# A change to a kernel

A Trainium2 kernel in raw Bass. Each change is traced through the code before it is run; then its result is given, and at the end why.

## The inputs

From the reference program:

~~~python
kernel_name = 'mk_vit_tower_cls_d2_tok_img1024_r4_af2195'
~~~

The reference program's inputs, by name, type and shape:

~~~text
x: float32 [32, 3, 96, 96]
cls_tok: float32 [1, 1, 256]
L0_tok_W: float32 [768, 256]
L0_tok_b: float32 [256]
L0_attn_Wq: float32 [256, 256]
L0_attn_bq: float32 [256]
L0_attn_Wk: float32 [256, 256]
L0_attn_bk: float32 [256]
L0_attn_Wv: float32 [256, 256]
L0_attn_bv: float32 [256]
L0_attn_dist_emb: float32 [511, 16]
L0_attn_Wo: float32 [256, 256]
L0_attn_bo: float32 [256]
L0_attn_ln_gamma: float32 [256]
L0_attn_ln_beta: float32 [256]
L0_ffn_ln1_g: float32 [256]
L0_ffn_ln1_b: float32 [256]
L0_ffn_ln2_g: float32 [256]
L0_ffn_ln2_b: float32 [256]
L0_ffn_Wq: float32 [256, 256]
L0_ffn_bq: float32 [256]
L0_ffn_Wk: float32 [256, 256]
L0_ffn_bk: float32 [256]
L0_ffn_Wv: float32 [256, 256]
L0_ffn_bv: float32 [256]
L0_ffn_Wo: float32 [256, 256]
L0_ffn_bo: float32 [256]
L0_ffn_Wr: float32 [256, 8]
L0_ffn_br: float32 [8]
L0_ffn_e_w1: float32 [8, 256, 1024]
L0_ffn_e_b1: float32 [8, 1024]
L0_ffn_e_w2: float32 [8, 1024, 256]
L0_ffn_e_b2: float32 [8, 256]
L1_attn_Wq: float32 [256, 256]
L1_attn_bq: float32 [256]
L1_attn_Wk: float32 [256, 256]
L1_attn_bk: float32 [256]
L1_attn_Wv: float32 [256, 256]
L1_attn_bv: float32 [256]
L1_attn_Wo: float32 [256, 256]
L1_attn_bo: float32 [256]
L1_attn_m: float32 [16]
L1_ffn_qw: float32 [256, 256]
L1_ffn_qb: float32 [256]
L1_ffn_kw: float32 [256, 64]
L1_ffn_kb: float32 [64]
L1_ffn_vw: float32 [256, 64]
L1_ffn_vb: float32 [64]
L1_ffn_ow: float32 [256, 256]
L1_ffn_ob: float32 [256]
L1_ffn_gate_w: float32 [256, 8]
L1_ffn_w1: float32 [8, 256, 512]
L1_ffn_w2: float32 [8, 512, 256]
L1_ffn_norm1_w: float32 [256]
L1_ffn_norm2_w: float32 [256]
~~~

## The kernel

This version passes the check below. Parts that the changes do not touch are left out, as marked.

~~~python
from contextlib import ExitStack
import numpy as np
import concourse.bass as bass
from concourse import mybir
F32 = mybir.dt.float32
I32, U32 = mybir.dt.int32, mybir.dt.uint32
ALU = mybir.AluOpType
ACT = mybir.ActivationFunctionType
AX = mybir.AxisListType
IMAGES, PER = 32, 3
GROUPS = -(-IMAGES // PER)
PATCH, SIDE = 16, 6
SEQ = SIDE * SIDE + 1
TOK = PER * SEQ
E, HEADS, HD = 256, 16, 16
CT = E // 128
# ... lines 17 to 24 left out
EXPERTS = 8
# ... lines 26 to 39 left out
COLS = ["a_bq", "a_bk", "a_bv", "f_g1", "f_b1", "f_g2", "f_b2", "f_bq", "f_bk", "f_bv",
        "g_qb", "g_kb", "g_vb", "l_m"]
MATS = ["a_Wq", "a_Wk", "a_Wv", "a_Wo", "f_Wq", "f_Wk", "f_Wv", "f_Wo", "l_Wq", "l_Wk", "l_Wv",
        "l_Wo", "g_Wq", "g_Wk", "g_Wv", "g_Wo"]
def build_tower(nc, A):
    ctx = ExitStack()
    with ctx:
        def sb(name, shape, dtype=F32):
            return ctx.enter_context(nc.sbuf_tensor("sb_" + name, shape, dtype))
        def sem(name):
            return ctx.enter_context(nc.semaphore(name))
        bank = [ctx.enter_context(nc.psum_tensor(f"bank{i}", [128, 512], F32)) for i in range(8)]
# ... lines 52 to 57 left out
        before = sb("before", [TOK, TOK])
# ... lines 59 to 89 left out
        LOGITS = sb("LOGITS", [TOK, GROUPS, EXPERTS])
# ... lines 91 to 103 left out
        w_dn = [sb(f"w_dn{i}", [128, F0 // 128 * E]) for i in range(2)]
        up3, dn3 = (H_all, SRC_all[:, F1 * CT:]), (SRC_all, SRC_all)
        mid_flat = sb("mid", [128, 2 * REL * HEADS + 2 * HS])
        mid = mid_flat[:, 0:F0 // 128 * TILE].rearrange("p (f t) -> p f t", t=TILE)
        X_dram = nc.dram_tensor("X_dram", [GROUPS * TOK + TILE, E], F32, kind="Internal").ap()
        SUM_dram = nc.dram_tensor("SUM_dram", [GROUPS * TOK + TILE, E], F32, kind="Internal").ap()
        LIST_dram = [nc.dram_tensor(f"LIST_dram{i}", [EXPERTS * SLOTS[i], 2], F32, kind="Internal").ap()
                     for i in range(2)]
        rel_scratch = {n: nc.dram_tensor("scratch_" + n, [2, TOK, REL * HEADS], F32, kind="Internal").ap()
                       for n in ("q", "k")}
        def of_group(t, g, width=E):
            return t[:, bass.ds(g * width, width)]
        DVE_LINKS = {"rel": 10, "causal": 7, "gqa": 8}
# ... lines 117 to 126 stand in the diff
                    xin=[TOK, E], h0=[TOK, E], res=[TOK, E], hold=[TOK, E], work=[TOK, E], work2=[TOK, E],
                    xT=[128, CT, TOK], qT=[128, CT, TOK], kT=[128, CT, TOK], qM=[128, CT, PER, TOK],
                    kB=[128, CT, TOK, HC], vB=[TOK, PER, E], sc=[TOK, HS], pr=[TOK, HS],
                    mx=[TOK, HEADS], sm=[TOK, HEADS], pT=[128, CHUNKS, TOK], cx=[SEQ, PER, E],
                    cT=[128, CT, TOK], st=[TOK, 6], mv=[TOK, 2], va=[TOK, 2], rs=[TOK, 2],
                    st2=[TOK, 6], mv2=[TOK, 2], va2=[TOK, 1], rs2=[TOK, 1]).items():
                L[n] = sb(f"{tag}_{n}", shape)
            L["x3"] = L["pT"][:].rearrange("p t q -> p (t q)").rearrange("p (c j r k) -> p c j (r k)", c=CT, j=PER, r=HPC)
            for n in ("x3", "xin", "xT_psum", "xT", "qk_psum", "v_psum", "qT", "kT", "qM", "kB", "vB", "s_psum",
                      "shifted", "exped", "probs", "pT_psum", "pT", "c_psum", "cx", "cT_psum", "cT", "o_psum",
                      "stat", "rstd", "stat2", "rstd2", "in2", "bias_in", "done", "dve", "pool"):
                if (tag, n) not in (("rel", "in2"), ("causal", "qT")):
                    L["s_" + n] = sem(f"{tag}_{n}")
            return L
        a1 = attention("rel", bank[0:4])
        a2 = attention("causal", bank[4:8])
# ... lines 143 to 149 stand in the diff
        y_flat = a1["qM"][:].rearrange("p c j t -> p (c j t)")
        y_sum, y_rows = y_flat[:, 0:E], y_flat[:, E:2 * E]
        patches = SRC_all[:, 0:PK * TOK].rearrange("p (k t) -> p k t", t=TOK)
        qe = mid_flat[0:TOK, 0:2 * REL * HEADS].rearrange("p (i r) -> p i r", i=2)
        relb = mid_flat[0:TOK, 2 * REL * HEADS:2 * REL * HEADS + 2 * HS].rearrange("p (i r) -> p i r", i=2)
        nT = sb("nT", [128, CT, TOK])
        gT = sb("gT", [128, CT, TOK])
        ln = dict(b=bank[0:4])
        kb_flat = a1["kB"][:].rearrange("p c t h -> p (c t h)")
        ln.update(xin=a1["xin"], hold=a1["hold"], xT=a1["xT"], q=a1["vB"], qT=a1["qT"], cT=a1["cT"],
                           sq=a1["sc"][:, 0:2 * E].rearrange("p (i e) -> p i e", i=2),
                           km=kb_flat[0:TOK, 0:PER * E].rearrange("p (j e) -> p j e", j=PER),
                           kv=kb_flat[:, PER * E:2 * PER * E].rearrange("p (c j d) -> p c j d", c=CT, j=PER))
# ... lines 163 to 165 left out
        for n in ("stat", "rstd", "xin", "xT_psum", "xT", "qkv_psum", "qkv", "squares", "norm2", "norm", "qn",
# ... lines 167 to 180 left out
        s_nT_psum = sem("s_nT_psum")
# ... lines 182 to 185 left out
        s_gT_psum = sem("s_gT_psum")
# ... lines 187 to 299 left out
        def load_expert(eng, M, e, b):
            up, down = (A["e_w1"], A["e_w2"]) if M is m0 else (A["g_w1"], A["g_w2"])
            for dst, src in ((up_of(M, b)[:, 0:CT * M["width"]], up), (down_of(M, b)[:, 0:M["nf"] * E], down)):
                eng.dma_start(dst, src[bass.ds(e, 1)].rearrange("o p n -> p (o n)")).then_inc(s_weights[b], 16)
# ... lines 304 to 309 left out
        def _(sp):
            def load(pairs, done):
                for dst, src in pairs:
                    sp.dma_start(dst, src).then_inc(done, 16)
            def send_relative(n):
                for i, way in enumerate(("q", "k")):
                    sp.wait_ge(s_qe, 6 * n + 3 * i + 3)
                    dst = rel_scratch[way][0]
                    sp.dma_start(dst, qe[:, i, :]).then_inc(s_qe_out[i], 16)
                for i, way in enumerate(("q", "k")):
                    sp.wait_ge(s_qe_out[i], 16 * (n + 1))
                    src = rel_scratch[way]
                    wide = REL * HEADS
                    for j in range(PER):
                        at = src.offset + j * SEQ * wide + (SEQ - 1) * HEADS
# ... lines 325 to 328 left out
                        dst = relb[j * SEQ:(j + 1) * SEQ, i, :]
                        if way == "k":
                            dst = dst.rearrange("p (r h) -> p r h", h=HEADS)
                        sp.dma_start(dst, bass.AP(tensor=src.tensor, offset=at, ap=ap)).then_inc(s_rel_in, 16)
            def relative_block(n, last=False):
                if not last:
                    sp.wait_ge(s_tok, n + 1)
                    at = bass.ds(n + 1, 1)
                    sp.dma_start(patches, A["xT"][at].rearrange("o p k t -> p (o k) t")).then_inc(s_patch, 16)
                send_relative(n)
            sp.dma_start(patches, A["xT"][0]).then_inc(s_patch, 16)
# ... lines 340 to 367 left out
            sp.dma_start(groups_of(H, 0, 1), sum_rows(0, 1)).then_inc(s_back[0], 16)
            sp.dma_start(groups_of(H, 1, GROUPS), sum_rows(1, GROUPS)).then_inc(s_back[1], 16)
            load_expert(sp, m1, 0, 0)
            load_expert(sp, m1, 1, 1)
            lists(m1)
            for k, (lo, hi) in enumerate(SPANS):
                sp.dma_start(groups_of(SRC, lo, hi), sum_rows(lo, hi)).then_inc(s_back[2 + k], 16)
            for lo, hi in SPANS:
                sp.wait_ge(s_fin, hi)
                sp.dma_start(A["out"][:, lo * E:hi * E], H[:, lo * E:hi * E]).then_inc(s_out, 16)
            sp.wait_ge(s_out, 16 * len(SPANS))
        @block.tensor
        def _(pe):
# ... lines 381 to 387 stand in the diff
                pe.wait_ge(L["s_xT"], L["at"] + n + 1)
                for w, dst in (("q", L["b"][1]), ("k", L["b"][2])):
                    for m in range(CT):
                        for c in range(CT):
                            last = nc.tensor.matmul(dst[:, m * TOK:(m + 1) * TOK],
                                                    mat(f"{p}_W{w}", c, m * 128, (m + 1) * 128), L["xT"][:, c, :],
                                                    start=(c == 0), stop=(c == CT - 1))
                last.then_inc(L["s_qk_psum"], 1)
            def project_values(L, n, p):
                pe.wait_ge(L["s_x3"], L["at"] + n + 1)
                for j in range(PER):
                    dst = (L["b"][0][0:TOK, j * E:(j + 1) * E] if j < 2 else L["b"][3][0:TOK, 0:E])
                    for c in range(CT):
                        last = nc.tensor.matmul(dst, L["x3"][:, c, j, :], mat(f"{p}_Wv", c), start=(c == 0), stop=(c == CT - 1))
                last.then_inc(L["s_v_psum"], 1)
            def scores(L, n):
                pe.wait_ge(L["s_qM"], L["at"] + n + 1)
                for c in range(CT):
                    pe.wait_ge(L["s_kB"], CT * (L["at"] + n) + c + 1)
                    for b, (lo, hi) in enumerate(((0, K0), (K0, SEQ))):
                        dst = L["b"][1 + b][0:TOK, 0:(hi - lo) * HEADS].rearrange("p (k h) -> p k h", h=HEADS)
                        for j in range(PER):
                            last = nc.tensor.matmul(dst[:, :, c * HC:(c + 1) * HC], L["qM"][:, c, j, :],
# ... lines 411 to 414 left out
            def transpose_probs(L, n):
                pe.wait_ge(L["s_probs"], L["at"] + n + 1)
                for t in range(CHUNKS):
                    w = min(HPC * SEQ, HS - t * HPC * SEQ)
                    dst = L["b"][0 if t < 3 else 3][0:w, (t % 3) * TOK:(t % 3 + 1) * TOK]
                    last = nc.tensor.transpose(dst, L["pr"][:, t * HPC * SEQ:t * HPC * SEQ + w], ident[0:TOK, 0:TOK])
                last.then_inc(L["s_pT_psum"], 1)
            def contexts(L, n):
                pe.wait_ge(L["s_pT"], L["at"] + n + 1)
                for j in range(PER):
                    dst = L["b"][1][0:SEQ, j * E:(j + 1) * E] if j < 2 else L["b"][2][0:SEQ, 0:E]
                    for t in range(CHUNKS):
                        h = min(HPC, HEADS - t * HPC)
                        at = t * HPC * HD
                        last = nc.tensor.matmul(dst[:, at:at + h * HD],
# ... lines 430 to 442 left out
            def output(L, n, p):
                pe.wait_ge(L["s_cT"], L["at"] + n + 1)
                for c in range(CT):
                    last = nc.tensor.matmul(L["b"][3][0:TOK, 0:E], L["cT"][:, c, :], mat(f"{p}_Wo", c),
                                            start=(c == 0), stop=(c == CT - 1))
                last.then_inc(L["s_o_psum"], 1)
# ... lines 449 to 456 left out
            def distances(n):
                for i, (x, table) in enumerate(((a1["qT"], relq), (a1["kT"], relk))):
                    for part in range(3):
                        u = 3 * i + part
                        lo, hi = REL_CUTS[part], REL_CUTS[part + 1]
                        if u == 0:
                            pe.wait_ge(a1["s_qT"], n + 1)
                        if u == 1:
                            pe.wait_ge(a1["s_kT"], CT * (n + 1))
                        if u >= 2:
                            pe.wait_ge(s_qe, 6 * n + u - 1)
                        dst = a1["b"][1 + u % 2][0:TOK, 0:(hi - lo) * HEADS]
                        dst = dst.rearrange("p (r h) -> p r h", h=HEADS)
                        for c in range(CT):
                            last = nc.tensor.matmul(dst[:, :, c * HC:(c + 1) * HC], x[:, c, :],
# ... lines 472 to 481 stand in the diff
                pe.wait_ge(s_T, n + 1)
                for c in range(CT):
                    last = nc.tensor.matmul(logits_psum, dstT[:, c, :], w[:, c, :],
                                            start=(c == 0), stop=(c == CT - 1))
                last.then_inc(s_logit, 1)
            def rank(M, part):
                lo, hi = PARTS[part]
                pe.wait_ge(M["s_chosen"], part + 1)
                def flat(x):
                    return x[:, lo:hi, :].rearrange("p g e -> p (g e)")
                dst = bank[0][0:TOK, lo * EXPERTS:hi * EXPERTS]
                nc.tensor.matmul(dst, before[:, :], flat(tmp8[1]), start=True, stop=False)
                last = nc.tensor.matmul(dst, ones[:, :], flat(tmp8[2]), start=False, stop=True)
                if part:
                    dst = bank[0][0:TOK, hi * EXPERTS:(hi + 1) * EXPERTS]
                    nc.tensor.matmul(dst, ones[:, :], flat(tmp8[1]), start=True, stop=False)
                    last = nc.tensor.matmul(dst, ones[:, :], flat(tmp8[2]), start=False, stop=True)
                last.then_inc(M["s_rank_psum"], 1)
            def first_layer(n, causal=True, last=False):
# ... lines 501 to 505 left out
                project_values(a1, n, "a")
                if causal:
                    project(a2, m, "f")
                    project_values(a2, m, "f")
                    scores(a2, m)
                pe.wait_ge(s_qe, 6 * n + 6)
                scores(a1, n)
                if not last:
                    embed(n + 1)
                if causal:
                    transpose_probs(a2, m)
                    contexts(a2, m)
                    transpose_ctx(a2, m)
                transpose_probs(a1, n)
                if causal:
                    output(a2, m, "f")
                contexts(a1, n)
                if not last:
# ... lines 524 to 530 stand in the diff
                if causal:
                    router(logits0_psum, m, s_nT, nT, wr0, s_log)
            pe.wait_ge(s_wtok, 16)
            embed(0, first=True)
            pe.wait_ge(s_const, 16 * N_CONST)
            transpose_in(a1, 0)
            project(a1, 0, "a")
            first_layer(0, causal=False)
            pe.wait_ge(s_rest, 16 * N_REST)
            with pe.Fori(1, GROUPS - 1) as n:
                first_layer(n)
            first_layer(GROUPS - 1, last=True)
            m = GROUPS - 1
            transpose_in(a2, m)
            project(a2, m, "f")
            rank(m0, 0)
            project_values(a2, m, "f")
            scores(a2, m)
            transpose_probs(a2, m)
# ... lines 550 to 556 stand in the diff
                pe.wait_ge(M["s_plan"], 1)
                def down(u, f, b):
                    pe.wait_ge(M["s_act"], RING + u * nf + f + 1)
                    return nc.tensor.matmul(bank[5][:, 0:E], mid[:, f, :], down_of(M, b)[:, f * E:(f + 1) * E],
                                            start=(f == 0), stop=(f == nf - 1))
                def tail(u, b):
                    down(u, nf - 2, b)
                    down(u, nf - 1, b).then_inc(M["s_down"], 1)
                def tile(i, b, e, t, parity, u):
                    pe.wait_ge(M["s_x_rows"], 16 * (u + 1))
                    carry_pe(bank[4])
                    pe.wait_ge(M["s_x_T"], u + 1)
                    carry_pe(bank[4])
                    for c in range(CT):
                        last = nc.tensor.transpose(bank[4][:, c * TILE:(c + 1) * TILE],
# ... lines 572 to 577 left out
                    for f in range(nf):
                        pe.wait_ge(M["s_act"], RING + u * nf + f - 3)
                        for c in range(CT):
                            at = c * width + f * 128
                            last = nc.tensor.matmul(bank[f % RING][:, 0:TILE], up_of(M, b)[:, at:at + 128], x_T[:, c, :],
# ... lines 583 to 594 left out
            def cos_block_1(n, first=False):
                if not first:
                    pe.wait_ge(ln["s_done"], n)
                pe.wait_ge(ln["s_xin"], n + 1)
                for c in range(CT):
                    last = nc.tensor.transpose(ln["b"][0][:, c * TOK:(c + 1) * TOK], ln["xin"][:, c * 128:(c + 1) * 128],
                                               ident[0:TOK, 0:TOK])
                last.then_inc(ln["s_xT_psum"], 1)
            def cos_block_2(n):
                pe.wait_ge(ln["s_xT"], n + 1)
                for i, w in enumerate("qkv"):
                    for c in range(CT):
                        last = nc.tensor.matmul(ln["b"][1 + i][0:TOK, 0:E], ln["xT"][:, c, :], mat(f"l_W{w}", c),
# ... lines 608 to 621 left out
                last.then_inc(ln["s_kv_psum"], 1)
            def cos_block_4(n):
                pe.wait_ge(ln["s_qT"], n + 1)
                pe.wait_ge(ln["s_kv"], n + 1)
                for c in range(CT):
                    for j in range(PER):
                        at = c * TOK + j * SEQ
                        last = nc.tensor.matmul(ln["b"][3][:, at:at + SEQ], ln["kv"][:, c, j, :],
                                                ln["qT"][:, c, j * SEQ:(j + 1) * SEQ], start=True, stop=True)
                last.then_inc(ln["s_cT_psum"], 1)
            def cos_block_5(n):
                pe.wait_ge(ln["s_cT"], n + 1)
                for c in range(CT):
# ... lines 635 to 669 stand in the diff
            cos_block_2(0)
            second_layer(0, gqa=False)
            with pe.Fori(1, GROUPS - 1) as n:
                second_layer(n)
# ... lines 674 to 686 stand in the diff
        @block.scalar
# ... lines 688 to 703 stand in the diff
                last.then_inc(L["s_xT"], 1)
                for c in range(CT):
                    last = nc.scalar.activation(
                        L["x3"][:, c].rearrange("p j (r k) -> p j r k", r=HPC),
                        src[:, c * TOK:(c + 1) * TOK].rearrange("p (j k) -> p j k", k=SEQ)[:, :, None, :]
                        .to_broadcast([128, PER, HPC, SEQ]), ACT.Identity,
                        bias=col(p + "_b1", c), scale=col(p + "_g1", c))
                last.then_inc(L["s_x3"], 1)
            def own_rows(L):
                blocks = L["qM"][:].rearrange("p c j (i k) -> p c (j i) k", k=SEQ)
                return blocks[:, :, 0:PER * PER:PER + 1, :]
            def queries_keys(L, n, bq, bk):
                act.wait_ge(L["s_qk_psum"], L["at"] + n + 1)
                if L is a1:
                    for c in range(CT):
                        last = nc.scalar.activation(L["qT"][:, c, :], L["b"][1][:, c * TOK:(c + 1) * TOK], ACT.Identity,
                                                    bias=col(bq, c))
                    last.then_inc(L["s_qT"], 1)
                for c in range(CT):
                    nc.scalar.activation(L["kT"][:, c, :], L["b"][2][:, c * TOK:(c + 1) * TOK], ACT.Identity,
                                         bias=col(bk, c)).then_inc(L["s_kT"], 1)
                if L is not a1:
                    for c in range(CT):
                        last = nc.scalar.activation(own_rows(L)[:, c],
                                                    L["b"][1][:, c * TOK:(c + 1) * TOK].rearrange("p (j k) -> p j k", k=SEQ),
                                                    ACT.Identity, bias=col(bq, c))
                    last.then_inc(L["s_qM"], 1)
            def spread_queries(L, n):
                act.wait_ge(L["s_qT"], n + 1)
                nc.scalar.activation(own_rows(L), L["qT"][:].rearrange("p c (j k) -> p c j k", k=SEQ), ACT.Copy)\
                    .then_inc(L["s_qM"], 1)
            def exps(L, n):
                act.wait_ge(L["s_shifted"], L["at"] + n + 1)
                nc.scalar.activation(L["pr"][:].rearrange("p (h k) -> p k h", h=HEADS),
                                     L["sc"][:].rearrange("p (k h) -> p k h", h=HEADS), ACT.Exp, scale=HD ** -0.5)\
                    .then_inc(L["s_exped"], 1)
            def probs_T(L, n):
                act.wait_ge(L["s_pT_psum"], L["at"] + n + 1)
                full = HPC * SEQ
                nc.scalar.activation(L["pT"][0:full, 0:3, :].rearrange("p t q -> p (t q)"), L["b"][0][0:full, 0:3 * TOK], ACT.Copy)
                nc.scalar.activation(L["pT"][0:full, 3:5, :].rearrange("p t q -> p (t q)"), L["b"][3][0:full, 0:2 * TOK], ACT.Copy)
                nc.scalar.activation(L["pT"][0:SEQ, 5, :], L["b"][3][0:SEQ, 2 * TOK:3 * TOK], ACT.Copy)\
                    .then_inc(L["s_pT"], 1)
            def ctx_out(L, n):
                act.wait_ge(L["s_c_psum"], L["at"] + n + 1)
                nc.scalar.activation(L["cx"][:, 0:2, :].rearrange("p j e -> p (j e)"), L["b"][1][0:SEQ, 0:2 * E], ACT.Copy)
                nc.scalar.activation(L["cx"][:, 2, :], L["b"][2][0:SEQ, 0:E], ACT.Copy).then_inc(L["s_cx"], 1)
            def ctx_T(L, n, bv):
                act.wait_ge(L["s_cT_psum"], L["at"] + n + 1)
                for c in range(CT):
                    last = nc.scalar.activation(L["cT"][:, c, :], L["b"][0][:, c * TOK:(c + 1) * TOK], ACT.Identity,
                                                bias=col(bv, c))
                last.then_inc(L["s_cT"], 1)
            def distances(n):
                for i in range(2):
                    for part in range(3):
# ... lines 760 to 762 left out
                        nc.scalar.activation(qe[:, i, lo * HEADS:hi * HEADS],
                                             a1["b"][1 + u % 2][0:TOK, 0:(hi - lo) * HEADS], ACT.Copy)\
                            .then_inc(s_qe, 1)
            def normed_T(n, first=False):
                act.wait_ge(s_nT_psum, n + 1)
# ... lines 768 to 771 left out
                act.wait_ge(a2["s_in2"], n + 1)
                act.dma_start(X_dram[bass.ds(n * TOK, TOK)], a2["work2"][:]).then_inc(s_rows, 16)
# ... lines 774 to 777 left out
            def first_layer(n, causal=True, last=False):
                m = n - 1
                queries_keys(a1, n, "a_bq", "a_bk")
                distances(n)
                spread_queries(a1, n)
                if causal:
                    copy_scaled(a2, m, "f")
                    queries_keys(a2, m, "f_bq", "f_bk")
                    exps(a2, m)
                    probs_T(a2, m)
                exps(a1, n)
                if causal:
                    ctx_out(a2, m)
                    ctx_T(a2, m, "f_bv")
                probs_T(a1, n)
# ... lines 793 to 795 left out
                ctx_T(a1, n, "a_bv")
# ... lines 797 to 815 left out
            queries_keys(a2, m, "f_bq", "f_bk")
            exps(a2, m)
            probs_T(a2, m)
            ctx_out(a2, m)
            ctx_T(a2, m, "f_bv")
            normed_T(m)
            gate_exps(1)
            def gelus(M, norm, bias):
# ... lines 824 to 826 left out
                def tile(i, b, e, t, parity, u):
# ... lines 828 to 830 left out
                    for c in range(CT):
                        kw = dict(bias=col("f_b2", c), scale=col("f_g2", c)) if norm else {}
                        last = nc.scalar.activation(x_T[:, c, :], bank[4][:, c * TILE:(c + 1) * TILE],
                                                    ACT.Identity if norm else ACT.Copy, **kw)
                    last.then_inc(M["s_x_T"], 1)
                    for f in range(nf):
                        act.wait_ge(M["s_up"], u * nf + f + 1)
                        kw = dict(bias=b_up[b][:, f:f + 1]) if bias else {}
                        nc.scalar.activation(mid[:, f, :], bank[f % RING][:, 0:TILE], ACT.Gelu, **kw)\
# ... lines 840 to 858 left out
            def cos_1(n):
                act.wait_ge(ln["s_xT_psum"], n + 1)
                nc.scalar.activation(ln["xT"][:].rearrange("p c t -> p (c t)"), ln["b"][0][:, 0:CT * TOK], ACT.Copy)\
                    .then_inc(ln["s_xT"], 1)
            def cos_2(n):
                act.wait_ge(ln["s_qkv"], n + 1)
                nc.scalar.activation(ln["sq"][:], ln["q"][:, 0:2, :], ACT.Square).then_inc(ln["s_squares"], 1)
            def cos_3(n):
                act.wait_ge(ln["s_qT_psum"], n + 1)
                nc.scalar.activation(ln["qT"][:].rearrange("p c t -> p (c t)"), ln["b"][0][:, 0:CT * TOK], ACT.Copy)\
                    .then_inc(ln["s_qT"], 1)
            def cos_4(n):
                act.wait_ge(ln["s_cT_psum"], n + 1)
                nc.scalar.activation(ln["cT"][:].rearrange("p c t -> p (c t)"), ln["b"][3][:, 0:CT * TOK], ACT.Copy)\
# ... lines 873 to 901 stand in the diff
            cos_2(0)
            second_layer(0, gqa=False)
            with act.Fori(1, GROUPS - 1) as n:
                second_layer(n)
            second_layer(GROUPS - 1, last=True)
            def sigmoid_exps(part):
                lo, hi = PARTS[part]
                act.wait_ge(s_glg, hi + 1)
                nc.scalar.activation(tmp8[0][:, lo:hi, :], LOGITS[:, lo:hi, :], ACT.Exp, scale=-1.0)\
# ... lines 911 to 917 stand in the diff
            ctx_T(a3, m, "g_vb")
            src_T(m)
            sigmoid_exps(1)
            gelus(m1, False, False)
        @block.vector
        def _(dve):
            link_no = {}
            def link(L, n, ins):
                k = link_no[L["tag"]] = link_no.get(L["tag"], 0) + 1
                ins.then_inc(L["s_dve"], 1)
                dve.wait_ge(L["s_dve"], L["dve_at"] + n * DVE_LINKS[L["tag"]] + k)
            def end_links(L):
# ... lines 930 to 942 left out
            def rel_norm(n):
                dve.wait_ge(a1["s_rstd"], n + 1)
                normed(a1["xin"][:], a1["h0"][:], a1["mv"][:, 0:1], a1["rs"][:, 0:1]).then_inc(a1["s_xin"], 1)
            def causal_pre(n, first=False):
# ... lines 947 to 951 left out
                normed(a2["xin"][:], of_group(H, n), a2["mv"][:, 0:1], a2["rs"][:, 1:2])
                normed(a2["res"][:], of_group(H, n), a2["mv"][:, 0:1], a2["rs"][:, 0:1]).then_inc(a2["s_xin"], 1)
            def keys(L, n):
                for c in range(CT):
                    dve.wait_ge(L["s_kT"], CT * (L["at"] + n) + c + 1)
                    nc.vector.tensor_tensor(
                        L["kB"][:, c], L["kT"][:, c, :, None].to_broadcast([128, TOK, HC]),
                        head_of_row[:, None, :].to_broadcast([128, TOK, HC]), ALU.mult).then_inc(L["s_kB"], 1)
            def values(L, n):
                dve.wait_ge(L["s_v_psum"], L["at"] + n + 1)
                for lo, hi, src in ((0, 2, L["b"][0]), (2, 3, L["b"][3])):
                    w = (hi - lo)
                    v = src[0:TOK, 0:w * E].rearrange("p (j h d) -> p j h d", j=w, h=HEADS)
                    m_ = third_of_head[:, None, :, None].to_broadcast([TOK, w, HEADS, HD])
                    last = nc.vector.tensor_tensor(L["vB"][:, lo:hi, :].rearrange("p j (h d) -> p j h d", h=HEADS),
                                                   v, m_, ALU.mult)
                last.then_inc(L["s_vB"], 1)
            def shift(L, n, extra):
                dve.wait_ge(L["s_s_psum"], L["at"] + n + 1)
                for b, (lo, hi) in enumerate(((0, K0), (K0, SEQ))):
                    s = L["b"][1 + b][0:TOK, 0:(hi - lo) * HEADS].rearrange("p (k h) -> p k h", h=HEADS)
                    o = L["sc"][:, lo * HEADS:hi * HEADS].rearrange("p (k h) -> p k h", h=HEADS)
                    if extra == "rel":
                        ins = nc.vector.tensor_tensor(o, s, relb[:, 0, lo * HEADS:hi * HEADS]
                                                      .rearrange("p (k h) -> p k h", h=HEADS), ALU.add)
                    elif extra == "causal":
                        ins = nc.vector.tensor_tensor(o, s, causal[:, lo:hi, None].to_broadcast(
                            [TOK, hi - lo, HEADS]), ALU.add)
                    else:
                        ins = nc.vector.tensor_copy(o, s)
                link(L, n, ins)
                link(L, n, nc.vector.tensor_reduce(L["mx"][:], L["sc"][:].rearrange("p (k h) -> p h k", h=HEADS),
                                                   AX.X, ALU.max))
                s = L["sc"][:].rearrange("p (k h) -> p k h", h=HEADS)
                nc.vector.tensor_tensor(s, s, L["mx"][:, None, :].to_broadcast([TOK, SEQ, HEADS]), ALU.subtract)\
                    .then_inc(L["s_shifted"], 1)
# ... lines 988 to 994 left out
            def rel_post(n):
# ... lines 996 to 1000 left out
                nc.vector.bn_aggr(a1["mv2"][:], a1["st2"][:]).then_inc(a1["s_stat2"], 1)
                dve.wait_ge(a1["s_rstd2"], n + 1)
                link(a1, n, normed(a1["work2"][:], a1["work"][:], a1["mv2"][:, 0:1], a1["rs2"][:, 0:1]))
                link(a1, n, nc.vector.tensor_tensor(a1["work2"][:], a1["work2"][:], row("a_g"), ALU.mult))
                nc.vector.tensor_tensor(of_group(H, n), a1["work2"][:], a1["hold"][:], ALU.add).then_inc(a1["s_done"], 1)
# ... lines 1006 to 1009 left out
            def gqa_pre(n, body):
# ... lines 1011 to 1017 left out
                normed(a3["xin"][:], of_group(H, n), a3["mv"][:, 0:1], a3["rs"][:, 0:1]).then_inc(a3["s_xin"], 1)
            def logits_in(n, s_in, s_done_, src, bias):
                dve.wait_ge(s_in, n + 1)
                dst = LOGITS[:].rearrange("p g e -> p (g e)")[:, bass.ds(n * EXPERTS, EXPERTS)]
                if bias:
                    nc.vector.tensor_tensor(dst, src, br0[:], ALU.add).then_inc(s_done_, 1)
                else:
                    nc.vector.tensor_copy(dst, src).then_inc(s_done_, 1)
            def causal_norm(n, first=False):
                link(a2, n, nc.vector.bn_stats(a2["st2"][:], a2["work"][:]))
                carry_dve()
                nc.vector.bn_aggr(a2["mv2"][:], a2["st2"][:]).then_inc(a2["s_stat2"], 1)
# ... lines 1030 to 1033 left out
                normed(a2["work2"][:], a2["work"][:], a2["mv2"][:, 0:1], a2["rs2"][:, 0:1]).then_inc(a2["s_in2"], 1)
                end_links(a2)
            def gqa_post(n):
# ... lines 1037 to 1042 left out
                nc.vector.scalar_tensor_tensor(a3["va2"][:], a3["mv2"][:, 0:1], a3["mv2"][:, 0:1], a3["mv2"][:, 1:2],
                                               ALU.mult, ALU.add).then_inc(a3["s_stat2"], 1)
                dve.wait_ge(a3["s_rstd2"], a3["at"] + n + 1)
                dve.wait_ge(s_rows, 32 * (GROUPS + n))
                nc.vector.scalar_tensor_tensor(a3["work2"][:], a3["work"][:], a3["rs2"][:, 0:1], row("g_n1"),
                                               ALU.mult, ALU.mult).then_inc(a3["s_in2"], 1)
            dve.wait_ge(s_const, 16 * N_CONST)
            def first_layer(n, causal=True, last=False):
# ... lines 1051 to 1053 left out
                keys(a1, n)
                values(a1, n)
                if causal:
                    keys(a2, m)
                    values(a2, m)
                    shift(a2, m, "causal")
                    normalise(a2, m)
                dve.wait_ge(s_relsum, n + 1)
                shift(a1, n, "rel")
# ... lines 1063 to 1071 left out
                if not last:
                    assert link_no["rel"] == DVE_LINKS["rel"] + 2
                    link_no["rel"] = 2
# ... lines 1075 to 1111 left out
            def choose1(part):
# ... lines 1113 to 1115 left out
                def pick(src, out):
                    mlink(nc.vector.tensor_reduce(of1(tmp1[0]), of(src), AX.X, ALU.max))
                    mlink(nc.vector.tensor_tensor(of(eq), of(src), wide(tmp1[0]), ALU.is_ge))
# ... lines 1119 to 1155 left out
            def list_entries(M, part):
# ... lines 1157 to 1164 left out
                rank = bank[0][0:TOK, lo * EXPERTS:hi * EXPERTS].rearrange("p (g e) -> p g e", e=EXPERTS)
# ... lines 1166 to 1176 left out
            def plan_tiles(M):
# ... lines 1178 to 1180 left out
                count = bank[0][0:1, n:n + EXPERTS]
# ... lines 1182 to 1212 left out
            keys(a2, m)
            values(a2, m)
            list_entries(m0, 0)
            shift(a2, m, "causal")
# ... lines 1217 to 1223 left out
            def weigh(M, bias):
                def out_of(u, b, e, t):
# ... lines 1226 to 1231 left out
                    src = bank[5][:, 0:E]
                    if bias:
                        nc.vector.tensor_tensor(y_sum[:], src, b_dn[b][:], ALU.add).then_inc(s_y_sum, 1)
                        dve.wait_ge(s_y_sum, u)
                        src = y_sum[:]
                    nc.vector.tensor_scalar(y_rows[:], src, lists_in[:, bass.ds(at + 1, 1)], None, ALU.mult)\
# ... lines 1238 to 1256 left out
            def cos_pre(n):
# ... lines 1258 to 1262 left out
                normed(ln["xin"][:], of_group(H, n), ln["mv"][:, 0:1], ln["rs"][:, 0:1]).then_inc(ln["s_xin"], 1)
            def cos_qkv(n):
                dve.wait_ge(ln["s_qkv_psum"], n + 1)
                for i, b in enumerate(("l_bq", "l_bk", "l_bv")):
                    last = nc.vector.tensor_tensor(ln["q"][:, i, :], ln["b"][1 + i][0:TOK, 0:E], row(b), ALU.add)
                last.then_inc(ln["s_qkv"], 1)
            def cos_lengths(n):
                dve.wait_ge(ln["s_squares"], n + 1)
                nc.vector.tensor_reduce(ln["ss"][:], ln["sq"][:].rearrange("p i (h d) -> p i h d", h=HEADS), AX.X, ALU.add)\
                    .then_inc(ln["s_dve"], 1)
                dve.wait_ge(ln["s_dve"], n * LN_LINKS + 2)
                nc.vector.tensor_scalar(ln["ss"][:], ln["ss"][:], EPS_A ** 2, None, ALU.max).then_inc(ln["s_norm2"], 1)
# ... lines 1275 to 1280 left out
                nc.vector.tensor_tensor(ln["km"][:], ln["q"][:, 1:2, :].to_broadcast([TOK, PER, E]),
                                        of_image[:, :, None].to_broadcast([TOK, PER, E]), ALU.mult)\
                    .then_inc(ln["s_km"], 1)
            def cos_kv(n):
                dve.wait_ge(ln["s_kv_psum"], n + 1)
                for c in range(CT):
                    last = nc.vector.scalar_tensor_tensor(
                        ln["kv"][:, c, :, :], ln["b"][1 + c][:, 0:PER * 128].rearrange("p (j d) -> p j d", j=PER),
                        inv_scale[:, 1, c:c + 1], same_head[:, None, :].to_broadcast([128, PER, 128]),
                        ALU.mult, ALU.mult)
                last.then_inc(ln["s_kv"], 1)
            def cos_post(n):
                dve.wait_ge(ln["s_o_psum"], n + 1)
# ... lines 1294 to 1323 stand in the diff
            cos_qkv(0)
            cos_lengths(0)
            dve.wait_ge(s_back[1], 16)
            second_layer(0, gqa=False)
            with dve.Fori(1, GROUPS - 1) as n:
                second_layer(n)
            second_layer(GROUPS - 1, last=True)
            m = GROUPS - 1
            choose1(0)
            keys(a3, m)
            values(a3, m)
            list_entries(m1, 0)
            shift(a3, m, "none")
            normalise(a3, m)
            gqa_post(m)
            logits_in(m, s_glog, s_glg, logits1_psum, False)
# ... lines 1340 to 1369 left out
        def _(pool):
# ... lines 1371 to 1384 left out
            def rel_biases(n, first=False):
                pool.wait_ge(a1["s_xin"], n + 1)
                nc.gpsimd.tensor_tensor(a1["res"][:], a1["xin"][:], row("a_bo"), ALU.add)
# ... lines 1388 to 1391 left out
            def rel_rstd2(n):
                pool.wait_ge(a1["s_stat2"], n + 1)
# ... lines 1394 to 1405 left out
            def causal_rstd2(n):
                pool.wait_ge(a2["s_stat2"], n + 1)
# ... lines 1408 to 1481 left out
            def first_layer(n, causal=True, last=False):
# ... lines 1483 to 1496 left out
                if not last:
                    assert link_no["rel"] == POOL_LINKS["rel"] + 1
                    link_no["rel"] = 1
# ... lines 1500 to 1527 left out
            def gqa_bias(n):
                pool.wait_ge(a3["s_xin"], a3["at"] + n + 1)
                nc.gpsimd.tensor_tensor(a3["hold"][:], a3["xin"][:], row("g_ob"), ALU.add).then_inc(a3["s_bias_in"], 1)
            def gqa_rstd2(n):
                pool.wait_ge(a3["s_stat2"], a3["at"] + n + 1)
                link(a3, n, nc.gpsimd.tensor_tensor(a3["rs"][:, 1:2], a3["va2"][:], eps[:, 2:3], ALU.add))
                pow_half(a3["rs2"][:], a3["rs"][:, 1:2]).then_inc(a3["s_rstd2"], 1)
            def second_layer(n, gqa=True, last=False):
                m = n - 1
                cos_inverse(n)
                if gqa:
                    gqa_bias(m)
                cos_bias(n, first=not gqa)
                if not last:
                    cos_rstd(n + 1)
                gqa_rstd(n, m if gqa else 0)
                if gqa:
                    gqa_rstd2(m)
                    assert link_no["gqa"] == POOL_LINKS["gqa"] + 1
                    link_no["gqa"] = 1
            cos_rstd(0)
            second_layer(0, gqa=False)
# ... lines 1550 to 1569 left out
def _layout(i):
# ... lines 1571 to 1576 left out
    a["xT"] = np.ascontiguousarray(xt.reshape(PK, 128, GROUPS, TOK).transpose(2, 1, 0, 3))
# ... lines 1578 to 1596 left out
    cols |= {"f_g1": i["L0_ffn_ln1_g"], "f_b1": i["L0_ffn_ln1_b"], "f_g2": i["L0_ffn_ln2_g"],
             "f_b2": i["L0_ffn_ln2_b"], "g_qb": i["L1_ffn_qb"], "g_kb": spread(i["L1_ffn_kb"]),
             "g_vb": spread(i["L1_ffn_vb"]), "l_m": np.repeat(i["L1_attn_m"], HD)}
    a["cols"] = np.stack([cols[n].reshape(CT, 128).T for n in COLS], 1)
    emb = i["L0_attn_dist_emb"]
    last = emb.shape[0] // 2
# ... lines 1603 to 1650 left out
~~~

## The check

Each version is built for the chip and then run in the instruction-level simulator with its race detector on. The run must end, and the outputs must be finite and agree with the reference within bounds. A version can fail by a data race, a semaphore race, a deadlock, NaN or inf, wrong values, a read of memory that it has not written, or a refusal by the build. The simulator fills memory that was never written with NaN and refuses most reads of bytes that still belong to an earlier tile.

## Change 1, to the kernel above

~~~diff
--- before.py
+++ after.py
@@ -117,10 +117,10 @@
         POOL_LINKS = {"rel": 2, "causal": 2, "gqa": 2}
         def attention(tag, banks, same_buffers=None):
             L = dict(tag=tag, b=banks, at=0, dve_at=0, pool_at=0)
-            L["in_bank"] = bank[6] if tag == "rel" else banks[0]
+            L["in_psum"] = (bank[6] if tag == "rel" else banks[0])[:, 0:CT * TOK]
             if same_buffers:
                 L.update(same_buffers)
-                L["tag"], L["at"] = tag, GROUPS
+                L["tag"], L["at"], L["in_psum"] = tag, GROUPS, bank[0][:, E:E + CT * TOK]
                 L["dve_at"], L["pool_at"] = (GROUPS * k[same_buffers["tag"]] for k in (DVE_LINKS, POOL_LINKS))
                 return L
             for n, shape in dict(
@@ -143,7 +143,7 @@
         a3 = attention("gqa", bank[4:8], same_buffers=a2)
         tokens_psum = bank[0][0:TOK, 0:E]
         logits0_psum = bank[5][0:TOK, 0:EXPERTS]
-        logits1_psum = bank[0][0:TOK, E:E + EXPERTS]
+        logits1_psum = bank[0][0:TOK, 480:480 + EXPERTS]
         s_zeroed = sem("s_zeroed")
         rows_flat = a1["kB"][:].rearrange("p c t h -> p (c t h)")
         x_rows = [[rows_flat[:, (2 * i + j) * E:(2 * i + j + 1) * E] for j in range(2)] for i in range(BUFS)]
@@ -381,7 +381,7 @@
             def transpose_in(L, n):
                 pe.wait_ge(L["s_xin"], L["at"] + n + 1)
                 for c in range(CT):
-                    last = nc.tensor.transpose(L["in_bank"][:, c * TOK:(c + 1) * TOK], L["xin"][:, c * 128:(c + 1) * 128],
+                    last = nc.tensor.transpose(L["in_psum"][:, c * TOK:(c + 1) * TOK], L["xin"][:, c * 128:(c + 1) * 128],
                                                ident[0:TOK, 0:TOK])
                 last.then_inc(L["s_xT_psum"], 1)
             def project(L, n, p):
@@ -472,10 +472,10 @@
                                                     table[:, lo:hi, :], start=(c == 0), stop=(c == CT - 1),
                                                     skip_group_check=True)
                         last.then_inc(s_qe_psum, 1)
-            def router_T(L, n, s_in, src, s_psum):
+            def router_T(L, dst, n, s_in, src, s_psum):
                 pe.wait_ge(s_in, L["at"] + n + 1)
                 for c in range(CT):
-                    last = nc.tensor.transpose(L["b"][0][:, c * TOK:(c + 1) * TOK], src[:, c * 128:(c + 1) * 128],
+                    last = nc.tensor.transpose(dst[:, c * TOK:(c + 1) * TOK], src[:, c * 128:(c + 1) * 128],
                                                ident[0:TOK, 0:TOK])
                 last.then_inc(s_psum, 1)
             def router(logits_psum, n, s_T, dstT, w, s_logit):
@@ -524,7 +524,7 @@
                     transpose_in(a1, n + 1)
                 transpose_ctx(a1, n)
                 if causal:
-                    router_T(a2, m, a2["s_in2"], a2["work2"], s_nT_psum)
+                    router_T(a2, bank[4], m, a2["s_in2"], a2["work2"], s_nT_psum)
                 output(a1, n, "a")
                 if not last:
                     project(a1, n + 1, "a")
@@ -550,7 +550,7 @@
             contexts(a2, m)
             transpose_ctx(a2, m)
             output(a2, m, "f")
-            router_T(a2, m, a2["s_in2"], a2["work2"], s_nT_psum)
+            router_T(a2, bank[4], m, a2["s_in2"], a2["work2"], s_nT_psum)
             router(logits0_psum, m, s_nT, nT, wr0, s_log)
             def experts(M):
                 nf, width = M["nf"], M["width"]
@@ -635,35 +635,34 @@
                     last = nc.tensor.matmul(ln["b"][0][0:TOK, 0:E], ln["cT"][:, c, :], mat("l_Wo", c),
                                             start=(c == 0), stop=(c == CT - 1))
                 last.then_inc(ln["s_o_psum"], 1)
-            def gqa_router_T(m):
-                pe.wait_ge(a3["s_x3"], a3["at"] + m + 2)
-                router_T(a3, m, a3["s_in2"], a3["work2"], s_gT_psum)
             def gqa_router(m):
+                router_T(a3, bank[0], m, a3["s_in2"], a3["work2"], s_gT_psum)
                 pe.wait_ge(s_glg, m + 1)
                 router(logits1_psum, m, s_gT, gT, wr1, s_glog)
             def second_layer(n, gqa=True, last=False):
                 m = n - 1
                 if gqa:
-                    project_values(a3, m, "g")
                     scores(a3, m)
                 cos_block_3(n)
+                cos_block_4(n)
                 if gqa:
                     transpose_probs(a3, m)
-                cos_block_4(n)
+                cos_block_5(n)
                 if gqa:
                     contexts(a3, m)
-                cos_block_5(n)
+                if not last:
+                    cos_block_1(n + 1)
+                transpose_in(a3, n)
                 if gqa:
                     transpose_ctx(a3, m)
-                    output(a3, m, "g")
-                if not last:
-                    cos_block_1(n + 1)
-                transpose_in(a3, n)
                 if not last:
                     cos_block_2(n + 1)
                 if gqa:
-                    gqa_router_T(m)
+                    output(a3, m, "g")
                 project(a3, n, "g")
+                if gqa:
+                    pe.wait_ge(a3["s_stat2"], a3["at"] + m + 1)
+                project_values(a3, n, "g")
                 if gqa:
                     gqa_router(m)
             cos_block_1(0, first=True)
@@ -674,13 +673,11 @@
             second_layer(GROUPS - 1, last=True)
             n = GROUPS - 1
             rank(m1, 0)
-            project_values(a3, n, "g")
             scores(a3, n)
             transpose_probs(a3, n)
             contexts(a3, n)
             transpose_ctx(a3, n)
             output(a3, n, "g")
-            router_T(a3, n, a3["s_in2"], a3["work2"], s_gT_psum)
             gqa_router(n)
             rank(m1, 1)
             experts(m1)
@@ -688,16 +685,16 @@
         def _(act):
             def copy_in(L, n):
                 act.wait_ge(L["s_xT_psum"], L["at"] + n + 1)
-                nc.scalar.activation(L["xT"][:].rearrange("p c t -> p (c t)"), L["in_bank"][:, 0:CT * TOK], ACT.Copy)\
+                nc.scalar.activation(L["xT"][:].rearrange("p c t -> p (c t)"), L["in_psum"], ACT.Copy)\
                     .then_inc(L["s_xT"], 1)
             def copy_three(L, n):
                 nc.scalar.activation(
                     L["x3"].rearrange("p c j (r k) -> p (c j) r k", r=HPC),
-                    L["in_bank"][:, 0:CT * TOK].rearrange("p (cj k) -> p cj k", k=SEQ)[:, :, None, :]
+                    L["in_psum"].rearrange("p (cj k) -> p cj k", k=SEQ)[:, :, None, :]
                     .to_broadcast([128, CT * PER, HPC, SEQ]), ACT.Copy).then_inc(L["s_x3"], 1)
             def copy_scaled(L, n, p):
                 act.wait_ge(L["s_xT_psum"], L["at"] + n + 1)
-                src = L["in_bank"][:, 0:CT * TOK]
+                src = L["in_psum"]
                 for c in range(CT):
                     last = nc.scalar.activation(L["xT"][:, c, :], src[:, c * TOK:(c + 1) * TOK], ACT.Identity,
                                                 bias=col(p + "_b1", c), scale=col(p + "_g1", c))
@@ -873,29 +870,29 @@
                     .then_inc(ln["s_cT"], 1)
             def src_T(n):
                 act.wait_ge(s_gT_psum, n + 1)
-                nc.scalar.activation(gT[:].rearrange("p c t -> p (c t)"), a3["b"][0][:, 0:CT * TOK], ACT.Copy)\
+                nc.scalar.activation(gT[:].rearrange("p c t -> p (c t)"), bank[0][:, 0:CT * TOK], ACT.Copy)\
                     .then_inc(s_gT, 1)
                 act.wait_ge(a3["s_in2"], a3["at"] + n + 1)
                 act.dma_start(X_dram[bass.ds(n * TOK, TOK)], a3["work2"][:]).then_inc(s_rows, 16)
                 act.dma_start(SUM_dram[bass.ds(n * TOK, TOK)], a3["work2"][:]).then_inc(s_rows, 16)
             def second_layer(n, gqa=True, last=False):
                 m = n - 1
-                if gqa:
-                    queries_keys(a3, m, "g_qb", "g_kb")
-                    exps(a3, m)
                 cos_3(n)
                 if gqa:
-                    probs_T(a3, m)
+                    exps(a3, m)
                 cos_4(n)
                 if gqa:
+                    probs_T(a3, m)
                     ctx_out(a3, m)
-                    ctx_T(a3, m, "g_vb")
                 if not last:
                     cos_1(n + 1)
                 copy_in(a3, n)
+                if gqa:
+                    ctx_T(a3, m, "g_vb")
                 copy_three(a3, n)
                 if not last:
                     cos_2(n + 1)
+                queries_keys(a3, n, "g_qb", "g_kb")
                 if gqa:
                     src_T(m)
             cos_1(0)
@@ -911,7 +908,6 @@
                     .then_inc(m1["s_exp"], 1)
             m = GROUPS - 1
             sigmoid_exps(0)
-            queries_keys(a3, m, "g_qb", "g_kb")
             exps(a3, m)
             probs_T(a3, m)
             ctx_out(a3, m)
@@ -1294,30 +1290,28 @@
                 dve.wait_ge(ln["s_bias_in"], n + 1)
                 nc.vector.tensor_tensor(of_group(H, n), ln["b"][0][0:TOK, 0:E], ln["hold"][:], ALU.add).then_inc(ln["s_done"], 1)
             dve.wait_ge(s_scale, 2)
-            def gqa_softmax(m):
-                keys(a3, m)
-                values(a3, m)
-                shift(a3, m, "none")
             def second_layer(n, gqa=True, last=False):
                 m = n - 1
                 if gqa:
-                    gqa_softmax(m)
+                    keys(a3, m)
+                    values(a3, m)
                 cos_norm(n)
                 if gqa:
+                    shift(a3, m, "none")
+                cos_kv(n)
+                if gqa:
                     normalise(a3, m)
-                cos_kv(n)
                 if not last:
                     cos_pre(n + 1)
                 cos_post(n)
                 gqa_pre(n, m if gqa else 0)
+                if not last:
+                    cos_qkv(n + 1)
+                    cos_lengths(n + 1)
                 if gqa:
                     gqa_post(m)
                     assert link_no["gqa"] == DVE_LINKS["gqa"] + 1
                     link_no["gqa"] = 1
-                if not last:
-                    cos_qkv(n + 1)
-                    cos_lengths(n + 1)
-                if gqa:
                     logits_in(m, s_glog, s_glg, logits1_psum, False)
             dve.sem_inc(s_glg, 1)
             cos_pre(0)
~~~

### Trace

1. Hunks in order.
 - `in_bank` becomes `in_psum`. It is bank 6 cols 0:222 for rel, bank 4 cols 0:222 for causal, and `bank[0][:, E:E + CT * TOK]` for gqa. TOK = 3*37 = 111, so that is bank 0 cols 256:478.
 - `logits1_psum` moves to bank 0 cols 480:488.
 - `transpose_in` writes `in_psum`.
 - `router_T` takes `dst`: bank 4 for a2, bank 0 cols 0:222 for a3.
 - PE `second_layer`: `project_values(a3, n)` moves into the previous trip behind an `s_stat2` wait. The cosine blocks are re-interleaved, `transpose_ctx` and `output` move later, and the `s_x3` wait with `at + m + 2` goes.
 - PE epilogue: one `project_values` and one explicit `router_T` go.
 - ACT: copies read `in_psum`, `src_T` reads bank 0, `queries_keys(a3, n)` moves to the end of the trip, and `ctx_T` follows `copy_in`.
 - DVE: `shift` follows `cos_norm`, `normalise` follows `cos_kv`, and `gqa_post` follows `cos_lengths(n + 1)`.

2. Shapes and extents. 256+222 = 478 and 480+8 = 488, both at most 512, so everything stays in one 2 KiB bank. `in_psum` is already sliced, and `copy_in` gives 222 columns to 222 columns. `copy_three` splits 222 into 6 by 37. PE writes and ACT reads are legal in PSUM.

3. Counts. Each trip n does `project`, `project_values` and `queries_keys` for group n. Trips 0..10 give 11 of each, and the epilogue needs only `scores(a3, 10)` onward. `gqa_router(n)` contains the removed `router_T`, so the transposes still number 11. Attention DVE links keep their order: shift, normalise, gqa_pre, gqa_post. For the cosine part, `cos_pre` still precedes `cos_lengths`.

4. Does the new order deadlock? A middle trip, n=5, m=4.
 - PE `scores(4)` needs `s_qM` and `s_kB`. ACT did `queries_keys(4)` last trip, and DVE begins with `keys(4)`.
 - DVE `values(4)` needs `s_v_psum`, posted last trip. `cos_norm(5)` then feeds `cos_block_3(5)`.
 - `shift(4)` feeds `exps(4)`, which comes after `cos_3(5)`. `cos_kv(5)` feeds `cos_block_4`, and `cos_4` feeds `cos_block_5`. `normalise(4)` feeds `transpose_probs(4)`, which sits ahead of `cos_block_5` but needs nothing from it.
 - `cos_post(5)` releases `cos_block_1(6)`, and `gqa_pre(5)` releases `transpose_in(a3, 5)`. ACT `copy_in(5)` precedes `ctx_T(4)`, and PE `transpose_in` precedes `transpose_ctx(4)`: the orders agree.
 - `cos_block_2(6)` precedes `output(4)`, and DVE `cos_qkv(6)` precedes `gqa_post(4)`. `s_stat2` from `gqa_post(4)` releases `project_values(5)`.
 No cycle appears in the printed lines. Trip 0 skips the gqa parts, and trip 10 skips those of n+1.

5. Are the SBUF buffers still protected? `x3` aliases `pT`. `copy_three(5)` comes after `ctx_T(4)`, whose `s_cT_psum` is posted after `contexts(4)` on PE. The page on TensorE says matmuls complete in program order, so `pT` has been read. Next trip `probs_T(5)` waits for `transpose_probs(5)`, issued after `project_values(5)` read `x3`. `vB` is rewritten by `values(5)` only after `s_v_psum`, which is later on PE than `contexts(4)`. `kT` and `qM` are rewritten by `queries_keys(5)` after `project(5)`, behind `scores(4)`, which had waited for `s_kB`. These close.

6. Banks 4 to 7. `project_values(5)` writes banks 4 and 7. Bank 4's context transposes were read by `ctx_T(4)`, closed by `output`'s `pe.wait_ge(L["s_cT"], ...)`. Bank 7's output was read by `gqa_post(4)` before its `s_stat2`. `project(5)` writes banks 5 and 6 after the contexts left them; the `s_cx` wait of `transpose_ctx` lies in left-out lines unchanged by the diff. `transpose_probs(5)` waits for `s_probs`, posted after DVE has passed `values(5)`.

7. Bank 0, late in the trip. `router_T(a3, bank[0], ...)` writes cols 0:222. ACT's `copy_in` and `copy_three` of cols 256:478 are closed by `project_values`, which waits `L["s_x3"]` at + n + 1. `cos_1(6)` is closed by `cos_block_2`'s `pe.wait_ge(ln["s_xT"], n + 1)`. The router's logits wait for `s_gT` and `s_glg`. In the epilogue, `rank(m1, 0)` leaves ranks in the low columns, which `router_T` overwrites. It waits for `s_in2`, posted by DVE after `list_entries(m1, 0)`, so the ranks have been used.

8. Bank 0, middle of the trip. PE issues:
 - `cos_block_1(n + 1)`, writing bank 0 cols 0:222, then `.then_inc(ln["s_xT_psum"], 1)`;
 - `transpose_in(a3, n)`, writing bank 0 cols 256:478, after only `pe.wait_ge(L["s_xin"], L["at"] + n + 1)`.
 ACT `cos_1(n + 1)` waits for `s_xT_psum` and reads `ln["b"][0][:, 0:CT * TOK]`, all 128 partitions of bank 0. Columns are disjoint, but bank and quadrants are the same. Does anything put that read before the second PE write?

9. `s_xin` comes from DVE `gqa_pre(n)`. DVE has by then passed `cos_pre(n + 1)` and `cos_post(n)`. The cosine semaphore that follows `cos_1(n + 1)` is `s_xT`, and its PE wait is in `cos_block_2(n + 1)`, two calls after `transpose_in`. DVE learns of `cos_1(n + 1)` only through `cos_qkv(n + 1)`, issued after `gqa_pre(n)`. Pool's `gqa_rstd(n)` precedes anything that follows `cos_1(n + 1)`. Part of `gqa_pre` is left out, but an earlier wait there on `cos_1(n + 1)` is not shown. The opposite order is not forced either: ACT issues `cos_1` before `copy_in`, which is the call that waits for `transpose_in`.

10. The old code put `transpose_in(a3, n)` in bank 4, so this pair did not share a bank. The Trainium skill's PSUM page says that a TensorE write and a ScalarE read in one bank and quadrant collide even at disjoint columns, and that guarding must be by bank and quadrant. The first trip has it already: `cos_block_1(1)`, then `transpose_in(a3, 0)`, against `cos_1(1)`.

11. Could timing hide it? ACT may still be in `ctx_out` while PE finishes both transposes, or `gqa_pre` may be slow enough for `cos_1` to end first. Neither is an ordering. A detector that demands ordering would report it on every schedule; one that looks at actual overlap might not.

12. Weighing. Counts, buffers, deadlock and the late bank 0 uses hold up. The open place is ACT's `cos_1(n + 1)` read beside PE's `transpose_in(a3, n)` write in bank 0, unordered by any printed line from trip 0 onward. The forecast is a race report for a PSUM bank conflict. Doubt remains over how strictly disjoint columns are judged.

Verdict before the run: it fails with a data race (chance of passing: 36 in 100).

### Result

The version failed with a data race.

~~~text
PsumBankConflict: PSUM bank conflict (core 0): PE WRITE(bank0) and the earlier Activation READ(bank0) both use PSUM bank 0, partitions 0-31, and nothing orders them: the earlier instruction is Activation instruction #716 and engine PE is only synchronized with Activation instructions through #715.
Prior Instruction I-4832 : ACT Activation wait:S[cos_xT_psum]>=2 out=[dt.float32@sb_rel_xT_set:[[222, 128], [1, 222]]] in=[dt.float32@bank0_set:[[512, 128], [1, 222]], 0, 1, 0] func=ActivationFunctionType.Copy  update:S[cos_xT]++1
Current Instruction I-2574 :  PE Matmult wait:S[causal_xin]>=12 out=[dt.float32@bank0_set+256:[[512, 128], [1, 111]]] in=[dt.float32@sb_ident_set:[[128, 111], [1, 111]], dt.float32@sb_causal_xin_set:[[256, 111], [1, 128]]] start_tensor_calc=True stop_tensor_calc=True is_transpose=True tile_size=(128, 128) tile_position=(0, 0) 
~~~

## Trying a fix

Steps 8 to 10 found it: I-4832 is `cos_1(1)`, waiting for `cos_xT_psum` >= 2, and I-2574 is `transpose_in(a3, 0)` at bank 0 offset 256, waiting only for `causal_xin` >= 12. PE needs `cos_xT` at n + 2 before that transpose.

~~~diff
--- before.py
+++ after.py
@@ -653,4 +653,5 @@
                 if not last:
                     cos_block_1(n + 1)
+                    pe.wait_ge(ln["s_xT"], n + 2)
                 transpose_in(a3, n)
                 if gqa:
~~~

The wait counts `cos_1(0)` through `cos_1(n + 1)`, so the read has ended before the transpose. ACT reaches `cos_1(n + 1)` after `ctx_out(m)`, whose `contexts(m)` PE has already issued, so no cycle arises. Trip 10 has neither the cosine transpose nor the wait. The printed uses of bank 0 later in the trip are closed by `s_x3`, `s_gT` and `s_glg`. A second fault in left-out lines remains possible, but passing is likely. Chance of passing: 86 in 100.

The patched version passed the check.

The run confirms that the wait removes the reported conflict and that no deadlock follows; the patched version was not run on a chip. It cures the fault and keeps the change's placements and call order. It gives up the overlap of `cos_1(n + 1)` with the PE transposes of `transpose_in(a3, n)`. The same wait in `cos_block_2(n + 1)` is now already met when PE reaches it.

## Why change 1 failed

The rule is that of the Trainium skill's PSUM page: TensorE writes and ScalarE reads are kept apart by bank and quadrant, not by column. Before the change gqa's input transposes went to bank 4, while `cos_1` read bank 0, so the pair needed no order. A chip would be harmed whenever the two overlap: that page measures `PSUM_COLLISION` with wrong reads. Not run on a chip.

The trace in hindsight. The forecast was right, and by the real cause. Steps 8 to 10 decided it, and they hold. The result settles the doubt of step 11: the report speaks of missing synchronization, with PE ordered only through ACT instruction #715 while the read is #716. It also settles the doubt over disjoint columns. Step 9 rested partly on the left-out lines of `gqa_pre`, step 6 on those of `transpose_ctx` and `gqa_post`, and step 7 on the unseen `PARTS` for "low columns". The patched version leaves the placements checked in steps 5 to 7 unchanged.

To carry over. When a PSUM region moves into a bank that another chain uses, check every pair of accesses, reads and writes alike, that two different engines make to one quadrant of that bank, disjoint columns included. Find the wait, direct or through a chain of waits, that stands before the later access; one in a later call does not order it.
